# A change to a kernel

A Trainium2 kernel in raw Bass for eight cores. Each change is traced through the code before it is run; then its result is given, and at the end why.

## The inputs

From the reference program:

~~~python
kernel_name = 'mk_macaron_d2_jaxref_r4_f19e78'
~~~

The reference program's inputs, by name, type and shape, before any split over the cores:

~~~text
L0_attn_x: float32 [2, 2048, 256]
L0_attn_q_w: float32 [256, 256]
L0_attn_k_w: float32 [256, 256]
L0_attn_v_w: float32 [256, 256]
L0_attn_Wq: float32 [16, 16, 16]
L0_attn_Wk: float32 [16, 16, 16]
L0_attn_g_w: float32 [256, 256]
L0_attn_g_b: float32 [256]
L0_attn_base_decay_logits: float32 [16, 16]
L0_attn_out_w: float32 [256, 256]
L0_attn_out_b: float32 [256]
L0_attn_ln_g: float32 [256]
L0_attn_ln_b: float32 [256]
L0_ffn_Win: float32 [256, 64]
L0_ffn_bin_: float32 [64]
L0_ffn_W1: float32 [64, 16]
L0_ffn_b1: float32 [64, 16]
L0_ffn_W2: float32 [64, 16]
L0_ffn_b2: float32 [64]
L0_ffn_Wout: float32 [64, 256]
L0_ffn_bout: float32 [256]
L1_attn_Wq: float32 [256, 256]
L1_attn_Wk: float32 [256, 256]
L1_attn_Wv: float32 [256, 256]
L1_attn_Wo: float32 [256, 256]
L1_attn_bo: float32 [256]
L1_ffn_wqkv: float32 [2, 256, 1536]
L1_ffn_q_scale: float32 [2, 64]
L1_ffn_k_scale: float32 [2, 64]
L1_ffn_wo: float32 [2, 512, 256]
L1_ffn_ln_g: float32 [2, 256]
L1_ffn_ln_b: float32 [2, 256]
L1_ffn_w1: float32 [2, 256, 1364]
L1_ffn_b1: float32 [2, 1364]
L1_ffn_w2: float32 [2, 682, 256]
L1_ffn_b2: float32 [2, 256]
~~~

## The kernel

This version passes the check below. Parts that the changes do not touch are left out, as marked.

~~~python
from contextlib import ExitStack
import numpy as np
import concourse.bass as bass
from concourse import mybir
ACT = mybir.ActivationFunctionType
ALU = mybir.AluOpType
AX_X = mybir.AxisListType.X
F32 = mybir.dt.float32
BF16 = mybir.dt.bfloat16
F32R = mybir.dt.float32r
I32 = mybir.dt.int32
P = 128
NCORES = 8
BATCHES = 2
B, T, D = 1, 2048, 256
NT = B * T // P
WT = T // P
# ... lines 18 to 20 left out
NG = NT // G
EPS = 1e-5
QT = 6
QN = QT * P
# ... lines 25 to 30 left out
def pipeline(units, unroll, stages, each_step=None):
    def program(eng):
        last_lag = max(lag for lag, _ in stages)
        for n in range(units + last_lag):
            for lag, stage in stages:
                if 0 <= n - lag < units:
                    stage(n - lag, (n - lag) % unroll)
            if each_step:
                each_step(n)
    return program
def after_first(n):
    return n > 0
def wait_reuse(eng, sem, unit, depth, per=1):
    if unit >= depth:
        eng.wait_ge(sem, (unit - (depth - 1)) * per)
def wait_apart(eng, *waits):
    for sem, count in waits:
        if count > 0:
            eng.wait_ge(sem, count)
# ... lines 50 to 62 left out
    def __init__(self, sb, name, g=G):
# ... lines 64 to 69 left out
    def __init__(self, S, name="ln"):
        self.parts, self.mean_var, self.var_eps, self.rstd = (
            S(f"{name}_{x}") for x in ("parts", "mean_var", "var_eps", "rstd"))
def ln_stats(nc, dve, b, s, x, n, p):
    for j in range(b.g):
        at = (n * b.g + j) * D
        nc.vector.bn_stats(b.parts[:, p, j, :], x[:, at:at + D]).then_inc(s.parts, 1)
# ... lines 77 to 85 left out
def ln_apply(nc, dve, b, s, x, z, n, p, z_ready, slot=None):
    dve.wait_ge(s.rstd, n + 1)
    for j in range(b.g):
        at = (n * b.g + j) * D
        nc.vector.tensor_scalar(z[:, p if slot is None else slot, j, :], x[:, at:at + D], b.mean_var[:, p, j, 0:1],
                                b.rstd[:, p, j:j + 1], ALU.subtract, ALU.mult).then_inc(z_ready, 1)
class KanWeights:
    NF, MT = 64, 8
    LOADS = 6
    def __init__(self, nc, c, c_early, w):
        sb = lambda name, shape, dt=F32: c.enter_context(nc.sbuf_tensor("kan_" + name, shape, dt))
        sb_early = lambda name, shape: c_early.enter_context(nc.sbuf_tensor("kan_" + name, shape, F32))
        NF, MT = self.NF, self.MT
# ... lines 99 to 108 left out
    def load(self, eng, loaded):
        for to, src in self.copies:
            eng.dma_start(to, src).then_inc(loaded, 16)
def token_wise_kan(nc, x, ident, kan, consts, arrived=None, loaded=None, W=None, inner=None, prefetch=None):
    NF, MT = kan.NF, kan.MT
    with ExitStack() as c:
        sb = lambda name, shape, dt=F32: c.enter_context(nc.sbuf_tensor(f"ff{Sems.phases}_{name}", shape, dt))
        ps = lambda name, n: c.enter_context(nc.psum_tensor(f"ff{Sems.phases}_{name}", [P, n, 512], F32))
# ... lines 117 to 129 left out
        ps_t, ps_s, ps_b, ps_g, ps_o = ps("kan_pt", KD), ps("kan_ps", 1), ps("kan_pb", 2), ps("kan_pg", 1), ps("kan_po", 2)
        S = Sems(nc)
# ... lines 132 to 134 left out
        s_done, s_ready, split_a, split_ready = S("s_done"), S("s_ready"), S("split_a"), S("split_ready")
        spread_done, relu_done, g_halves, g_ready = S("spread_done"), S("relu_done"), S("g_done"), S("g_ready")
        out_done, x_done = S("out_done"), S("x_done")
        load = W.attention(S, 0, NG) if W else NoLoad()
# ... lines 139 to 142 left out
        with nc.Block() as block:
# ... lines 144 to 200 left out
            def _(act):
# ... lines 202 to 205 left out
                def turned(n, p):
                    wait_reuse(act, s_done, n, 2)
# ... lines 208 to 210 left out
                def s_out(n, p):
                    act.wait_ge(s_done, n + 1)
                    wait_reuse(act, split_ready, n, 2, 2)
                    nc.scalar.activation(s32[:, p, :], ps_s[:, 0, :], ACT.Identity, bias=b_in).then_inc(s_ready, 1)
                def relus(first, last):
                    def stage(n, p):
                        for j in range(first, last):
# ... lines 218 to 220 left out
                            nc.scalar.activation(h[:, j, :], ps_b[:, j % 2, :], ACT.Relu, bias=b1c[:, j:j + 1],
                                                 scale=w1c[:, j:j + 1]).then_inc(relu_done, 1)
# ... lines 223 to 226 left out
            def _(pe):
# ... lines 228 to 237 left out
                def project(n, p):
# ... lines 239 to 244 left out
                    last.then_inc(s_done, 1)
# ... lines 246 to 285 left out
class MemoryWeights:
    LOADS, SEL_LOADS = 8, 1
    def __init__(self, nc, c, w):
        sb = lambda name, shape, dt=F32: c.enter_context(nc.sbuf_tensor("mem_" + name, shape, dt))
# ... lines 290 to 303 left out
    def load(self, eng, loaded, sel_loaded):
        for to, src in self.copies:
            eng.dma_start(to, src).then_inc(loaded, 16)
        eng.dma_start(*self.sel_copy).then_inc(sel_loaded, 16)
def decay_memory(nc, x, ident, consts, w, loaded, sel_loaded):
    DH = 16
    with ExitStack() as c:
        sb = lambda name, shape, dt=F32: c.enter_context(nc.sbuf_tensor("mem_" + name, shape, dt))
# ... lines 312 to 316 left out
        with ExitStack() as c2:
            sb2 = lambda name, shape, dt=F32: c2.enter_context(nc.sbuf_tensor("mem_" + name, shape, dt))
            ps = lambda name, n: c2.enter_context(nc.psum_tensor("mem_" + name, [P, n, 512], F32))
# ... lines 320 to 336 left out
            with nc.Block() as block:
                @block.sync
                def _(sp):
                    def load_rope(n, p):
                        wait_reuse(sp, roped, n, 2, 8)
                        at = n % (NG // B)
                        sp.dma_start(rope[:, p, :, :], w.rope[:, :, ds(at * GT, GT)]).then_inc(rope_in[p], 16)
# ... lines 344 to 357 left out
                def _(act):
# ... lines 359 to 377 left out
                    def cast_sel(n, p):
                        if n == 0:
                            act.wait_ge(sel_loaded, 16)
                        some = slice(4 * n, 4 * n + 4)
                        nc.scalar.activation(w.sel[:, some, :], w.sel_f[:, some, :], ACT.Identity).then_inc(sel_cast, 1)
# ... lines 383 to 436 left out
                def _(pe):
# ... lines 438 to 477 left out
                    order = []
# ... lines 479 to 491 left out
def memory_scan(nc, q_r, k_g, v_p, decay, w):
    NC = T // GT
    UN = 4 * NC
    with ExitStack() as c:
        sb = lambda name, shape, dt=F32: c.enter_context(nc.sbuf_tensor("scan_" + name, shape, dt))
        ps = lambda name, n: c.enter_context(nc.psum_tensor("scan_" + name, [P, n, 512], F32))
# ... lines 498 to 502 left out
        S = Sems(nc)
# ... lines 504 to 582 left out
def memory_out(nc, x, consts, y, z, w):
    g, BANKS = 2, 4
    ng = NT // g
    with ExitStack() as c:
        sb = lambda name, shape, dt=F32: c.enter_context(nc.sbuf_tensor("mo_" + name, shape, dt))
# ... lines 588 to 590 left out
        ps_o = c.enter_context(nc.psum_tensor("mo_po", [P, BANKS, g * D], F32))
        S = Sems(nc)
        out_done, h_done, t2_done, x_done = (S(name) for name in ("out_done", "h_done", "t2_done", "x_done"))
        s = LnSems(S)
        with nc.Block() as block:
# ... lines 596 to 599 left out
            def _(pe):
                def out(n, p):
                    wait_reuse(pe, h_done, n, BANKS)
                    for j in range(g):
                        for hf in range(2):
                            at = hf * B * T + (n * g + j) * P
# ... lines 606 to 610 left out
            def _(dve):
# ... lines 612 to 625 left out
                def scale(n, p):
# ... lines 627 to 643 left out
MT = 6
# ... lines 645 to 649 left out
        self.size = size
        self.before = [sum(size[:n]) for n in range(len(size) + 1)]
# ... lines 652 to 670 left out
class LateNorm:
# ... lines 672 to 678 left out
    def sides(self, n, j):
        tile = self.groups.before[n] + j
        at = tile_at(self.first + tile)
        return self.inner[:, at:at + P], self.late[:, tile * P:(tile + 1) * P]
    def stats(self, dve, n, p):
        nc, groups = self.nc, self.groups
        dve.wait_ge(self.shifted[n], 32 * groups.size[n])
# ... lines 686 to 691 left out
    def scale(self, pool, n, p):
        ln_scale(self.nc, pool, self.ln, self.s, self.consts, n, p, self.groups.before[n + 1], self.groups.size[n])
class EnterInner:
# ... lines 695 to 706 left out
    def scale(self, pool, n, p):
# ... lines 708 to 716 left out
    def apply(self, act, n, p):
        act.wait_ge(self.shift_ready, n + 1)
        for j in range(self.g):
            at = tile_at(n * self.g + j)
# ... lines 721 to 724 left out
    own, before = n % 3, (n - 1) % 3
    return min(own, before), max(own, before), 2 if n == 0 else 0 if own < before else 1
class WeightLoad:
    COLS, RING = 512, 3
    def __init__(self, nc, S, stage, tag, matrices, steps):
        self.nc, self.stage, self.pieces = nc, stage, []
# ... lines 731 to 740 left out
    def issue(self, sp, n):
        for i, r, _, _, src in self.of_step(n):
            wait_reuse(sp, self.low_ready, i, self.RING)
            sp.dma_start(self.stage[:, r, :], src).then_inc(self.arrived[r], 16)
    def high(self, act, n):
        for i, r, high, _, _ in self.of_step(n):
            act.wait_ge(self.arrived[r], i // self.RING * 16 + 16)
# ... lines 748 to 757 left out
        self.stage = c.enter_context(nc.sbuf_tensor("lw_stage", [P, WeightLoad.RING, WeightLoad.COLS], F32))
# ... lines 759 to 770 left out
def window_attention(nc, inner, ident, consts, w, W, layer, masks, first, nt, skip, late, shifted, groups, norm):
    L_TURN, L_PROJ, L_QK, L_ATT, L_LATE = 0, 1, 2, 3, 4
# ... lines 773 to 775 left out
    with ExitStack() as c:
        sb = lambda name, shape, dt=F32: c.enter_context(nc.sbuf_tensor(tag + name, shape, dt))
# ... lines 778 to 801 left out
        ps = lambda name: c.enter_context(nc.psum_tensor(tag + name, [P, 512], F32))
        ps_qk = [ps("ps_q"), ps("ps_k")]
        ps_s = [ps("ps_s0"), ps("ps_s1")]
# ... lines 805 to 807 left out
        S = Sems(nc)
        load = W.mlp(S, layer, nt - 1)
        table_arrived = [S(f"table_in{i}") for i in range(3)]
        loaded, cleared, table_ready = S("loaded"), S("cleared"), S("table_ready")
# ... lines 812 to 817 left out
        s_done, max_done, nmx_ready, exp_done = S("s_done"), S("max_done"), S("nmx_ready"), S("exp_done")
        rsum_ready, p_turned, pT_ready = S("rsum_ready"), S("p_turned"), S("pT_ready")
        p_ready = [S("p_ready_first"), S("p_ready_second")]
        pv_done, oT_high, oT_low, wo_done, inner_done = (
# ... lines 822 to 828 left out
        with nc.Block() as block:
# ... lines 830 to 856 left out
            def _(pool):
                for part in hT:
                    nc.gpsimd.memset(part[:, 0, 1, 0:1].bitcast(F32), 0.0).then_inc(cleared, 1)
                for part in kT:
                    nc.gpsimd.memset(part[:, :, 2, :].bitcast(F32), 0.0).then_inc(cleared, 1)
                nc.gpsimd.memset(v[:, 3, :], 0.0).then_inc(cleared, 1)
# ... lines 863 to 885 left out
            def _(act):
# ... lines 887 to 894 left out
                def copy_v(n, u):
                    act.wait_ge(v_done, n + 1)
                    wait_reuse(act, pv_done, n - skip, 3, 4)
# ... lines 898 to 904 left out
                def turned_qk(n, u):
                    if n == 0:
                        act.wait_ge(cleared, 5)
                    wait_reuse(act, s_done, n - skip, 1, 2)
# ... lines 909 to 913 left out
                def exps(half):
                    def stage(n, u):
                        act.wait_ge(nmx_ready, (n - skip) * 2 + half + 1)
                        for hd in range(4 * half, 4 * half + 4):
                            nc.scalar.activation(pr[:, hd, :], pr[:, hd, :], ACT.Exp,
                                                 bias=nmx[:, u % 2, hd:hd + 1],
                                                 accum_out=sums[:, u % 2, hd:hd + 1]).then_inc(exp_done, 1)
                    return stage
                def normalise_first(n, u):
                    act.wait_ge(rsum_ready, (n - skip) * 2 + 1)
                    for hd in range(4):
                        nc.scalar.activation(pr[:, hd, :], pr[:, hd, :], ACT.Identity,
                                             scale=rsum[:, u % 2, hd:hd + 1]).then_inc(p_ready[0], 1)
                def p_out(*js):
                    def stage(n, u):
                        for j in js:
                            act.wait_ge(p_turned, (n - skip) * 4 + j + 1)
                            wait_reuse(act, pv_done, (n - skip) * 4 + j, 2)
# ... lines 932 to 934 left out
                def o_high(n, u):
                    act.wait_ge(pv_done, (n - skip) * 4 + 4)
# ... lines 937 to 944 left out
            def _(dve):
# ... lines 946 to 972 left out
                def sum_squares(n, u):
# ... lines 974 to 976 left out
                    nc.vector.reduce_sum(ss[:, u % 2, :], squares[:, :, :].rearrange("p i (h d) -> p (i h) d", h=HL),
                                         AX_X).then_inc(ss_done, 1)
# ... lines 979 to 992 left out
                def mask_max(half):
                    def stage(n, u):
# ... lines 995 to 997 left out
                        dve.wait_ge(s_done, (n - skip) * 2 + half + 1)
                        if n > skip:
                            dve.wait_ge(p_turned, (n - skip - 1) * 4 + 2 * half + 2)
                        for hd in range(4 * half, 4 * half + 4):
                            nc.vector.tensor_tensor_reduce(
                                out=pr[:, hd, :], in0=ps_s[hd % 2][:, hd // 2 % 2 * 256:hd // 2 % 2 * 256 + 256],
                                in1=mask[:, which, :], scale=1.0, scalar=-3.4e38, op0=ALU.add, op1=ALU.max,
                                accum_out=mx[:, u % 2, hd:hd + 1]).then_inc(max_done, 1)
                        dve.wait_ge(max_done, (n - skip) * 8 + 4 * half + 4)
                        some = slice(4 * half, 4 * half + 4)
# ... lines 1008 to 1010 left out
                def invert_sums(half):
                    def stage(n, u):
                        some = slice(4 * half, 4 * half + 4)
                        dve.wait_ge(exp_done, (n - skip) * 8 + 4 * half + 4)
                        nc.vector.reciprocal(rsum[:, u % 2, some], sums[:, u % 2, some]).then_inc(rsum_ready, 1)
                    return stage
                def normalise_second(n, u):
                    dve.wait_ge(rsum_ready, (n - skip) * 2 + 2)
                    for hd in range(4, 8):
                        nc.vector.tensor_scalar(pr[:, hd, :], pr[:, hd, :], rsum[:, u % 2, hd:hd + 1], None,
                                                ALU.mult).then_inc(p_ready[1], 1)
# ... lines 1022 to 1032 left out
            def _(pe):
                def turn_h(n, u):
                    if n > L_LATE + skip:
                        pe.wait_ge(inner_done, n - skip - L_LATE)
# ... lines 1037 to 1042 left out
                def project(i, out, done):
                    def stage(n, u):
                        if i == 0:
                            if n == 0:
                                pe.wait_ge(cleared, 2)
# ... lines 1048 to 1051 left out
                        if i == 2:
                            pe.wait_ge(hT_low, min(n + 2, nt) * 2)
                            wait_reuse(pe, inner_done, n - skip, L_LATE - L_PROJ + 1)
# ... lines 1055 to 1058 left out
                def turn_qk(n, u):
                    pe.wait_ge(qk_ready, n + 1)
                    wait_reuse(pe, qk_low, n, 1, 2)
                    wait_reuse(pe, max_done, n - skip, 1, 8)
# ... lines 1063 to 1067 left out
                def scores(half):
                    def stage(n, u):
                        if half == 0:
                            if n == skip:
                                pe.wait_ge(cleared, 5)
                            pe.wait_ge(qk_low, n * 2 + 2)
                        else:
                            pe.wait_ge(max_done, (n - skip) * 8 + 4)
                        low, high, _ = key_slots(n)
                        for j in range(2 * half, 2 * half + 2):
                            for e in range(2):
                                rows = slice(DL * e, DL * e + DL)
                                at = j % 2 * 256
                                last = add_products(nc, ps_s[e][:, at:at + 256].rearrange("p (s t) -> p s t", s=2), [
                                    (qT[a][rows, j, :], kT[b][rows, j, low:high + 1:high - low, :]) for a, b in PARTS_OF])
                        last.then_inc(s_done, 1)
                    return stage
                def turn_p(*js):
                    def stage(n, u):
                        for j in js:
                            pe.wait_ge(p_ready[j // 2], (n - skip) * 4 + j % 2 * 2 + 2)
# ... lines 1089 to 1091 left out
                            for e in range(2):
                                for slot in range(2):
                                    at = (2 * e + slot) * P
# ... lines 1095 to 1098 left out
                def weigh(*js):
                    def stage(n, u):
                        if js[0] == 0:
                            pe.wait_ge(v_ready, n + 1)
                            wait_reuse(pe, oT_low, n - skip, 1)
                        low, high, _ = key_slots(n)
                        windows = (n, n) if n == 0 else (n, n - 1) if n % 3 == low else (n - 1, n)
                        for j in js:
                            pe.wait_ge(pT_ready, (n - skip) * 4 + j + 1)
                            for slot in range(2):
                                vs = windows[slot] % 4 if n or slot == 0 else 3
                                for e in range(2):
                                    hd = 2 * j + e
                                    last = nc.tensor.matmul(ps_o[DL * e:DL * e + DL, j * P:(j + 1) * P],
                                                            v[:, vs, hd * DL:(hd + 1) * DL], pT[:, j % 2, 2 * e + slot, :],
                                                            start=(slot == 0), stop=(slot == 1))
                            last.then_inc(pv_done, 1)
                    return stage
# ... lines 1117 to 1133 left out
        last = nc.tensor.matmul(out, lhs, rhs, start=(i == 0), stop=(i == len(pairs) - 1))
    return last
def gated_mlp(nc, inner, ident, consts, w, W, layer, following, first, groups, late, norm, finish):
# ... lines 1137 to 1141 left out
    RING = MT + MT // 2
    tag = f"gm{Sems.phases}_"
    with ExitStack() as c:
        sb = lambda name, shape, dt=F32: c.enter_context(nc.sbuf_tensor(tag + name, shape, dt))
        ps = lambda name, n: c.enter_context(nc.psum_tensor(tag + "ps_" + name, [P, n, 512], F32))
# ... lines 1147 to 1157 left out
        S = Sems(nc)
        cols_in = S("cols_in")
        load = W.attention(S, following, ng + 1) if following is not None else NoLoad()
# ... lines 1161 to 1167 left out
        at = lambda n, j: tile_at(first + groups.before[n] + j)
        with nc.Block() as block:
# ... lines 1170 to 1247 left out
            def _(act):
# ... lines 1249 to 1260 left out
                def gelus(first, last):
                    def stage(n, p):
                        for m in range(first, last + 1):
# ... lines 1264 to 1272 left out
                            if m > first:
                                act.wait_ge(u_ready, n * MT + m)
                                if n * MT + m - 1 >= RING:
                                    act.wait_ge(out_done, groups.halves_before[(n * MT + m - 1 - RING) // MT + 1])
# ... lines 1277 to 1282 left out
            def _(pe):
                def turn(n, p):
                    wait_reuse(pe, zT_ready, n, 1, KD)
                    pe.wait_ge(z_ready, 2 * groups.before[n + 1])
                    turn_group(nc, ps_t, z, ident, p, groups.size[n]).then_inc(z_turned, 1)
                def hidden(first, last):
                    def stage(n, p):
                        pe.wait_ge(z_low, n * KD + KD)
                        for m in range(first, last):
                            both = ((1, ps_g, g_done, gelu_ready), (0, ps_a, a_done, u_ready))
                            for which, out, done, read in both if m < MT - 1 else both[:1]:
# ... lines 1294 to 1297 left out
                                at = (which * MT + m) * P
# ... lines 1299 to 1314 left out
HF, DF = 16, 16
NU = B * HF
CUTS = 2
PAIR_ROWS = ((0, 2), (1, 1))
DEPTH_S = DF * sum(many for _, many in PAIR_ROWS)
UPPER = P // 2
class FullWeights:
    def __init__(self, nc, c):
        self.wo = c.enter_context(nc.sbuf_tensor("full_wo", [P, KD, D], F32))
        self.bo = c.enter_context(nc.sbuf_tensor("full_bo", [P, D], F32))
def attention_inputs(nc, x, x_own, ident, consts, w, q_parts, k_parts, v_all, x_dram, x_stored, own, full, wo_in):
    rows_own, rows_dram = own
    tiles = [G] * NG + [QG] * (QT // QG)
    units = len(tiles)
    before = [sum(tiles[:u]) for u in range(units + 1)]
# ... lines 1330 to 1332 left out
    PAIRS = NT // 2
    with ExitStack() as c:
        sb = lambda name, shape, dt=F32: c.enter_context(nc.sbuf_tensor("ai_" + name, shape, dt))
        ps = lambda name, n: c.enter_context(nc.psum_tensor("ai_ps_" + name, [P, n, 512], F32))
# ... lines 1337 to 1342 left out
        S = Sems(nc)
# ... lines 1344 to 1352 left out
        with nc.Block() as block:
            @block.sync
            def _(sp):
# ... lines 1356 to 1359 left out
                def store(u, p):
                    to, at = (k_parts, first_col(u)) if is_key(u) else (q_parts, first_col(u) - T)
                    for m in range(2):
                        sp.wait_ge(low_ready, u * 2 + m + 1)
                        for part in range(CUTS):
                            sp.dma_start(to[8 * m:8 * m + 8, part, :, at:at + width(u)],
                                         parts[:, p, m, part, 0:width(u)].bitcast(F32)).then_inc(stored[p][m], 16)
                pipeline(units, 2, [(0, store)])(sp)
# ... lines 1368 to 1371 left out
            def _(pool):
                def scale(u, p):
                    ln_scale(nc, pool, ln, s, consts, u, p, before[u + 1], tiles[u])
                def gather(u, p):
# ... lines 1376 to 1378 left out
                    for t in range(2 * u, min(2 * u + 2, QT)):
# ... lines 1380 to 1382 left out
                pipeline(units, 2, [(0, scale), (0, gather)])(pool)
            @block.scalar
            def _(act):
# ... lines 1386 to 1397 left out
                def v_out(pair):
                    to_v = v_all[:, :].rearrange("p (h t d) -> p t h d", h=HF, t=WT)
                    act.wait_ge(v_done, pair + 1)
                    for j in range(2):
                        nc.scalar.activation(to_v[:, 2 * pair + j, :, :],
                                             ps_v[:, pair % 2, j * D:(j + 1) * D].rearrange("p (h d) -> p h d", h=HF),
                                             ACT.Identity).then_inc(v_ready, 1)
                pipeline(units, 2, [(1, turned), (2, tops), (2, early_pair(v_out))])(act)
                for pair in range(EARLY, PAIRS):
                    v_out(pair)
            @block.vector
            def _(dve):
                def statistics(u, p):
                    if u == NG:
                        dve.wait_ge(gathered, 16 * QT)
# ... lines 1413 to 1423 left out
                def cut(u, p):
                    for m in range(2):
                        at = u * 2 + m
                        dve.wait_ge(top_ready, at + 1)
                        top, low = (parts[:, p, m, i, 0:width(u)] for i in range(CUTS))
                        nc.vector.tensor_tensor(low, ps_q[:, 2 * p + m, 0:width(u)], top,
                                                ALU.subtract).then_inc(low_ready, 1)
                pipeline(units, 2, [(1, normalise), (0, statistics), (3, cut)])(dve)
            @block.tensor
            def _(pe):
# ... lines 1434 to 1445 left out
                            last = nc.tensor.matmul(ps_q[:, 2 * p + m, 0:width(u)],
                                                    wp[:, k, 1 if is_key(u) else 0, m * P:(m + 1) * P],
                                                    zT[:, k, first_col(u):first_col(u) + width(u)],
                                                    start=(k == 0), stop=(k == KD - 1))
                        last.then_inc(qk_done, 1)
                def v_products(pair):
                    if pair >= 2:
                        pe.wait_ge(v_ready, (pair - 1) * 2)
                    for j in range(2):
                        for k in range(KD):
                            last = nc.tensor.matmul(ps_v[:, pair % 2, j * D:(j + 1) * D],
                                                    zT[:, k, (2 * pair + j) * P:(2 * pair + j + 1) * P], wp[:, k, 2, :],
                                                    start=(k == 0), stop=(k == KD - 1))
                    last.then_inc(v_done, 1)
                pipeline(units, 2, [(1, turn), (2, products), (2, early_pair(v_products))])(pe)
                for pair in range(EARLY, PAIRS):
                    v_products(pair)
        S.close()
EARLY = 4
def early_pair(each):
    def stage(u, p):
        if 2 <= u < 2 + EARLY:
            each(u - 2)
    return stage
def attention_heads(nc, ident, q_parts, k_parts, v_all, o_all):
# ... lines 1471 to 1486 stand in the diff
        num = sb("num", [P, QH])
# ... lines 1488 to 1495 stand in the diff
        cleared, va_ready, m_done, max_done = (S(y) for y in ("cleared", "va_ready", "m_done", "max_done"))
        top_ready = S("top_ready")
        m2_high, m2_low, m2T_ready, m_placed = S("m2_high"), S("m2_low"), S("m2T_ready"), S("m_placed")
# ... lines 1499 to 1505 stand in the diff
                def load(n, u, at, arrived):
                    for part, many in PAIR_ROWS:
                        rows = slice(at, at + DF * many)
                        sp.dma_start(k_st[rows, u, :], k_parts[n, 0:many, :, :].rearrange("i d t -> (i d) t")).then_inc(
                            arrived, 16)
                        sp.dma_start(q_st[rows, u, :], q_parts[n, part, :, :].unsqueeze(0).to_broadcast(
# ... lines 1512 to 1523 stand in the diff
                    for a in range(4):
                        sp.dma_start(q_st[DEPTH_S:DEPTH_S + CUTS, u, :].rearrange(
                            "p (t a j) -> p t a j", t=QT, a=4)[:, :, a, :],
                            m2T[32 * a:32 * a + CUTS, :, :]).then_inc(m_placed, 16)
                pipeline(NU, 2, [(2, load_exp), (0, load_max), (2, place_max)])(sp)
            @block.gpsimd
            def _(pool):
                for i, (area, value) in enumerate(((m2[:, :, :].bitcast(F32), 0.0), (k_st[32:64, :, :], 1.0), (va[:, :, :, :], 1.0))):
                    if i:
                        pool.wait_ge(cleared, i)
                    nc.gpsimd.memset(area, value).then_inc(cleared, 1)
                pool.wait_ge(cleared, 3)
                def copy_v(n, u):
                    wait_apart(pool, (pv_done, (n - 1) * (WT // 2)))
                    nc.gpsimd.tensor_copy(va[:, u, :, 0:DF], v_all[:, n * (WT * DF):(n + 1) * (WT * DF)].rearrange(
                        "p (t d) -> p t d", t=WT)).then_inc(va_ready, 1)
                def finish_eps(n, u):
                    pool.wait_ge(sum_done, n + 1)
                    nc.gpsimd.tensor_scalar(den[:, 0, :, :], o_sum[:, :, :, DF], 1e-8, None, ALU.add).then_inc(den_step, 1)
                def finish(n, u):
                    pool.wait_ge(den_step, n * 2 + 2)
                    to = o_all[:, :].rearrange("p (c j r) -> p j c r", c=2, j=3)[:, :, :, n * DF:(n + 1) * DF]
                    nc.gpsimd.tensor_tensor(to, o_sum[:, :, :, 0:DF], den[:, 1, :, :].unsqueeze(3).to_broadcast([P, 3, 2, DF]),
                                            ALU.mult).then_inc(o_done, 1)
                pipeline(NU, 2, [(L_EXP, copy_v), (L_OUT, finish_eps), (L_OUT, finish)])(pool)
# ... lines 1549 to 1572 stand in the diff
                def finish_sum(n, u):
                    dve.wait_ge(num_turned, n + 1)
                    wait_reuse(dve, o_done, n, 1)
                    nc.vector.tensor_copy(o_odd[:, :, :, :], turned[:, :, 1, :, 0:DF + 1]).then_inc(odd_done, 1)
                    dve.wait_ge(odd_done, n + 1)
                    nc.vector.tensor_tensor(o_sum[:, :, :, :], turned[:, :, 0, :, 0:DF + 1], o_odd[:, :, :, :],
                                            ALU.add).then_inc(sum_done, 1)
                def finish_inverse(n, u):
                    dve.wait_ge(den_step, n * 2 + 1)
                    nc.vector.reciprocal(den[:, 1, :, :], den[:, 0, :, :]).then_inc(den_step, 1)
# ... lines 1583 to 1595 stand in the diff
                    dve.wait_ge(m2_high, n + 1)
                    nc.vector.scalar_tensor_tensor(m2[:, :, 1], mtop[:, u, :], -1.0, m2[:, :, 0], ALU.mult,
                                                   ALU.subtract).then_inc(m2_low, 1)
                def turn_max(n, u):
                    dve.wait_ge(m2_low, n + 1)
# ... lines 1601 to 1609 stand in the diff
                    t, ch = divmod(i, KC)
# ... lines 1611 to 1630 stand in the diff
                    def stage(n, u):
# ... lines 1632 to 1643 stand in the diff
                def turn_out(n, u):
                    pe.wait_ge(num_ready, n + 1)
                    for j in range(3):
# ... lines 1647 to 1664 stand in the diff
    with ExitStack() as c:
        sb = lambda name, shape, dt=F32: c.enter_context(nc.sbuf_tensor("ao_" + name, shape, dt))
        ps = lambda name, n: c.enter_context(nc.psum_tensor("ao_ps_" + name, [P, n, 512], F32))
        wo, bo = full.wo, full.bo
        oT = sb("oT", [P, 2, KD, 2 * P])
        out = sb("out", [P, 4, 2 * D])
        ps_t, ps_o = ps("t", 2 * KD), ps("o", 2 * B)
        S = Sems(nc)
        enter = EnterInner(nc, sb, S, x, inner, consts, 2)
        keep = sb("keep", [P, 1])
        keep_in = S("keep_in")
        o_turned, oT_ready, out_done, out_ready, x_done = (
            S(y) for y in ("o_turned", "oT_ready", "out_done", "out_ready", "x_done"))
        with nc.Block() as block:
            @block.sync
            def _(sp):
                sp.dma_start(keep[:, :], keep_first).then_inc(keep_in, 16)
            @block.gpsimd
            def _(pool):
                enter.clear()
                pipeline(QT // 2, 2, [(0, lambda n, p: enter.scale(pool, n, p))])(pool)
            @block.tensor
            def _(pe):
                pe.wait_ge(wo_in, 32)
                def turn(n, p):
                    wait_reuse(pe, oT_ready, n, 2, KD)
                    for j in range(2 * B):
                        for k in range(KD):
                            at = (n * 2 * B + j) * D + k * P
                            last = nc.tensor.transpose(ps_t[:, p * KD + k, j * P:(j + 1) * P], o_all[:, at:at + P],
                                                       ident[:, :])
                    last.then_inc(o_turned, 1)
                def project(n, p):
                    pe.wait_ge(oT_ready, n * KD + KD)
                    wait_reuse(pe, out_ready, n, 2, B)
                    for b in range(B):
                        for t in range(2):
                            at = (t * B + b) * P
                            for k in range(KD):
                                last = nc.tensor.matmul(ps_o[:, p * B + b, t * D:(t + 1) * D], oT[:, p, k, at:at + P],
                                                        wo[:, k, :], start=(k == 0), stop=(k == KD - 1))
                        last.then_inc(out_done, 1)
                pipeline((QT // 2), 2, [(1, project), (0, turn)])(pe)
            @block.scalar
            def _(act):
# ... lines 1710 to 1714 left out
                pipeline((QT // 2), 2, [(0, turned), (1, lambda n, p: enter.apply(act, n, p))])(act)
            @block.vector
            def _(dve):
                dve.wait_ge(wo_in, 32)
                def add(n, p):
# ... lines 1720 to 1726 left out
                    for b in range(B):
                        xs = x[:, (b * WT + n * 2) * D:(b * WT + n * 2 + 2) * D]
# ... lines 1729 to 1733 left out
                pipeline(QT // 2, 2, [(0, add), (0, enter_stats)])(dve)
# ... lines 1735 to 1739 left out
def build(nc, ins, out):
    Sems.phases = 0
    x_stored, out_stored = nc.alloc_semaphore("x_stored"), nc.alloc_semaphore("out_stored")
    with ExitStack() as c:
        rows_own = c.enter_context(nc.sbuf_tensor("rows_own", [P, QT], I32))
        ident = c.enter_context(nc.sbuf_tensor("identity", [P, P], F32))
        consts = c.enter_context(nc.sbuf_tensor("consts", [P, 3, 16], F32))
        x = c.enter_context(nc.sbuf_tensor("x_tiles", [P, NT * D], F32))
# ... lines 1748 to 1750 left out
        q_parts = nc.dram_tensor("q_parts", [NU, CUTS, DF, QN], F32).ap()
        k_parts = nc.dram_tensor("k_parts", [NU, CUTS, DF, T], F32).ap()
        c_memory = c.enter_context(ExitStack())
        kan = KanWeights(nc, c, c_memory, of("k_"))
        memory = MemoryWeights(nc, c_memory, of("m_"))
        S_memory, S = Sems(nc), Sems(nc)
# ... lines 1757 to 1759 left out
        with nc.Block() as block:
# ... lines 1761 to 1768 left out
            def _(act):
                kan.load(act, kan_loaded)
# ... lines 1771 to 1775 left out
        token_wise_kan(nc, x, ident, kan, consts, arrived, kan_loaded,
                       prefetch=lambda sp: memory.load(sp, memory_loaded, sel_loaded))
# ... lines 1778 to 1781 left out
        W = LocalWeights(nc, c, of("l_"))
        inner = c.enter_context(nc.sbuf_tensor("inner", [P, (NT + 1) * D], F32))
# ... lines 1784 to 1786 left out
        x_own = c.enter_context(nc.sbuf_tensor("x_own", [P, QT * D], F32))
        with ExitStack() as c_full:
            o_all = c_full.enter_context(nc.sbuf_tensor("o_all", [P, QT * D], F32))
            v_all = c_full.enter_context(nc.sbuf_tensor("v_all", [P, NU * WT * DF], F32))
# ... lines 1791 to 1798 left out
        local_transformer(nc, x_own, inner, ident, consts, {**of("l_"), "table": ins["l_table_own"]}, W,
                          [ins["l_mask_own"], ins["l_mask"]], QT, HALO_TILES, OWN_GROUPS, rows(out), out_stored, False)
# ... lines 1801 to 1818 left out
def memory_arrays(q_w, k_w, v_w, Wq, Wk, g_w, g_b, base_decay_logits, out_w, out_b, ln_g, ln_b):
    proj = np.stack([by_block(a.T) for a in (q_w, k_w, v_w, g_w)], 2)
    rank = np.zeros((P, 8, P), np.float32)
    for m, (w, hf) in enumerate(((Wq, 0), (Wq, 1), (Wk, 0), (Wk, 1))):
        for h in range(8):
            at = slice(16 * h, 16 * h + 16)
# ... lines 1825 to 1848 left out
    last = 5 * P
# ... lines 1850 to 1868 left out
def rotary_table(first, tiles):
# ... lines 1870 to 1877 left out
    scale = base[None, :] ** power[:, None]
    scale = np.concatenate([scale, scale], 1)
# ... lines 1880 to 1887 left out
    own, before = np.where(j <= i, 0, far), np.where(j >= i, 0, far)
# ... lines 1889 to 1932 left out
~~~

## The check

Each version is built for the chip and then run in the instruction-level simulator with its race detector on. The run must end, and the outputs must be finite and agree with the reference within bounds. A version can fail by a data race, a semaphore race, a deadlock, NaN or inf, wrong values, a read of memory that it has not written, or a refusal by the build. The simulator fills memory that was never written with NaN and refuses most reads of bytes that still belong to an earlier tile.

## Change 1, to the kernel above

~~~diff
--- before.py
+++ after.py
@@ -1471,16 +1471,18 @@
     COLS = 512
     KC = T // COLS
     QH = QN // 2
-    NM = QT * KC
+    NM, PAIRS = QT * KC, QT * KC // 2
+    NX = WT * QN // COLS
     PM = 8
+    RING = PM * QN // COLS
     EXP_ROWS, MAX_ROWS = slice(0, DEPTH_S + CUTS), slice(UPPER, UPPER + DEPTH_S)
     with ExitStack() as c:
         sb = lambda name, shape, dt=F32: c.enter_context(nc.sbuf_tensor("ah_" + name, shape, dt))
         q_st = sb("q_st", [P, 2, QN])
         k_st = sb("k_st", [P, 2, T])
         va = sb("va", [P, 2, WT, 32])
-        pm = sb("pm", [P, PM, QN])
-        mpart = sb("mpart", [P, 2, QT, KC])
+        pm = sb("pm", [P, PM * QN])
+        mpart = sb("mpart", [P, 2, QT, KC // 2])
         mtop = sb("mtop", [P, 2, QT])
         m2 = sb("m2", [P, QT, 32], F32R)
         m2T = sb("m2T", [P, QT, 32])
@@ -1488,8 +1490,8 @@
         o_sum = sb("o_sum", [P, 3, 2, DF + 1])
         o_odd = sb("o_odd", [P, 3, 2, DF + 1])
         den = sb("den", [P, 2, 3, 2])
-        ps_m = [c.enter_context(nc.psum_tensor(f"ah_ps_m{i}", [P, COLS], F32)) for i in range(3)]
-        ps_s = [c.enter_context(nc.psum_tensor(f"ah_ps_s{i}", [P, 2, COLS], F32)) for i in range(2)]
+        ps_m = [c.enter_context(nc.psum_tensor(f"ah_ps_m{i}", [P, 2, COLS], F32)) for i in range(2)]
+        ps_s = [c.enter_context(nc.psum_tensor(f"ah_ps_s{i}", [P, COLS], F32)) for i in range(3)]
         ps_o = c.enter_context(nc.psum_tensor("ah_ps_o", [P, COLS], F32))
         S = Sems(nc)
         max_in, exp_in = [S(f"max_in{i}") for i in range(2)], [S(f"exp_in{i}") for i in range(2)]
@@ -1499,7 +1501,7 @@
         s_done, p_ready, pv_done, num_ready = (S(y) for y in ("s_done", "p_ready", "pv_done", "num_ready"))
         num_turned, odd_done, sum_done, den_step, o_done = S("num_turned"), S("odd_done"), S("sum_done"), S("den_step"), S("o_done")
         L_MAX, L_PLACE, L_EXP, L_LATE, L_OUT = 0, 1, 1, 2, 2
-        LATE = 6
+        LATE = 9
         with nc.Block() as block:
             @block.sync
             def _(sp):
@@ -1512,12 +1514,12 @@
                             [many, DF, QN])).then_inc(arrived, 16)
                         at += DF * many
                 def load_max(n, u):
+                    wait_reuse(sp, m_done, n, 2, PAIRS)
+                    load(n, u, UPPER, max_in[u])
+                def load_exp(n, u):
                     if n == 0:
                         sp.wait_ge(cleared, 3)
-                    wait_reuse(sp, m_done, n, 2, NM)
-                    load(n, u, UPPER, max_in[u])
-                def load_exp(n, u):
-                    wait_reuse(sp, s_done, n, 2, WT)
+                    wait_reuse(sp, s_done, n, 2, NX)
                     load(n, u, 0, exp_in[u])
                 def place_max(n, u):
                     sp.wait_ge(m2T_ready, n + 1)
@@ -1549,24 +1551,26 @@
             @block.scalar
             def _(act):
                 def max_high(n, u):
+                    if n == 0:
+                        act.wait_ge(cleared, 3)
                     act.wait_ge(top_ready, n + 1)
                     wait_reuse(act, m2T_ready, n, 1)
                     nc.scalar.activation(m2[:, :, 0], mtop[:, u, :], ACT.Identity, scale=-1.0).then_inc(m2_high, 1)
                 def exps(first, last):
                     def stage(n, u):
                         for i in range(first, last):
-                            act.wait_ge(s_done, n * WT + i + 1)
-                            wait_apart(act, (pv_done, (n * WT + i - PM) // 2 + 1))
-                            nc.scalar.activation(pm[:, i % PM, :].rearrange("p (a t) -> p a t", a=2),
-                                                 ps_s[i % 2][:, :, 0:QH], ACT.Exp, scale=DF ** -0.5).then_inc(p_ready, 1)
+                            act.wait_ge(s_done, n * NX + i + 1)
+                            wait_apart(act, (pv_done, (n * NX + i - RING) // 3 + 1))
+                            nc.scalar.activation(pm[:, i % RING * COLS:(i % RING + 1) * COLS], ps_s[i % 3][:, :], ACT.Exp,
+                                                 scale=DF ** -0.5).then_inc(p_ready, 1)
                     return stage
                 def numerators(n, u):
                     act.wait_ge(pv_done, (n + 1) * (WT // 2))
                     wait_reuse(act, num_turned, n, 1)
                     nc.scalar.activation(num[:, :], ps_o[:, 0:QH], ACT.Identity).then_inc(num_ready, 1)
-                pipeline(NU, 2, [(L_LATE, exps(WT - LATE, WT - LATE + 1)), (L_PLACE, max_high),
-                                 (L_LATE, exps(WT - LATE + 1, WT)), (L_EXP, exps(0, 2)), (L_OUT, numerators),
-                                 (L_EXP, exps(2, WT - LATE))])(act)
+                pipeline(NU, 2, [(L_LATE, exps(NX - LATE, NX - LATE + 1)), (L_PLACE, max_high),
+                                 (L_LATE, exps(NX - LATE + 1, NX)), (L_EXP, exps(0, 3)), (L_OUT, numerators),
+                                 (L_EXP, exps(3, NX - LATE))])(act)
             @block.vector
             def _(dve):
                 turned = ps_o[:, 0:QH].rearrange("p (j e c r) -> p j e c r", j=3, e=2, c=2)
@@ -1583,13 +1587,15 @@
                 def maxima(first, last):
                     def stage(n, u):
                         for i in range(first, last):
-                            dve.wait_ge(m_done, n * NM + i + 1)
+                            dve.wait_ge(m_done, n * PAIRS + i + 1)
                             if i == 0:
                                 wait_reuse(dve, top_ready, n, 2)
-                            nc.vector.reduce_max(mpart[:, u, i // KC, i % KC:i % KC + 1], ps_m[i % 3][:, :], AX_X).then_inc(max_done, 1)
+                            nc.vector.reduce_max(mpart[:, u, i // 2, i % 2:i % 2 + 1],
+                                                 ps_m[i % 2][:, :, :].rearrange("p a k -> p (a k)"),
+                                                 AX_X).then_inc(max_done, 1)
                     return stage
                 def top(n, u):
-                    dve.wait_ge(max_done, n * NM + NM)
+                    dve.wait_ge(max_done, n * PAIRS + PAIRS)
                     wait_reuse(dve, m2_low, n, 2)
                     nc.vector.reduce_max(mtop[:, u, :], mpart[:, u, :, :], AX_X).then_inc(top_ready, 1)
                 def max_low(n, u):
@@ -1601,9 +1607,9 @@
                     wait_reuse(dve, m_placed, n, 1, 4 * 16)
                     nc.vector.transpose(m2T[:, :, :].rearrange("p t j -> p (t j)"),
                                         m2[:, :, :].rearrange("p t j -> p (t j)").bitcast(F32)).then_inc(m2T_ready, 1)
-                pipeline(NU, 2, [(L_MAX, maxima(0, 2)), (L_PLACE, max_low), (L_PLACE, turn_max), (L_MAX, maxima(2, 14)),
-                                 (L_OUT, finish_sum), (L_MAX, maxima(14, 18)), (L_OUT, finish_inverse),
-                                 (L_MAX, maxima(18, NM)), (L_MAX, top)])(dve)
+                pipeline(NU, 2, [(L_MAX, maxima(0, 1)), (L_PLACE, max_low), (L_PLACE, turn_max), (L_MAX, maxima(1, 7)),
+                                 (L_OUT, finish_sum), (L_MAX, maxima(7, 9)), (L_OUT, finish_inverse),
+                                 (L_MAX, maxima(9, PAIRS)), (L_MAX, top)])(dve)
             @block.tensor
             def _(pe):
                 def for_max(i):
@@ -1611,20 +1617,26 @@
                     def stage(n, u):
                         if i == 0:
                             pe.wait_ge(max_in[u], (n // 2 + 1) * 16 * 2 * len(PAIR_ROWS))
-                        wait_reuse(pe, max_done, n * NM + i, 3)
-                        nc.tensor.matmul(ps_m[i % 3][:, :], q_st[MAX_ROWS, u, t * P:(t + 1) * P].bitcast(F32R),
-                                         k_st[MAX_ROWS, u, ch * COLS:(ch + 1) * COLS].bitcast(F32R), start=True,
-                                         stop=True).then_inc(m_done, 1)
-                    return stage
-                def for_exp(t):
+                        if i % 2 == 0:
+                            wait_reuse(pe, max_done, n * PAIRS + i // 2, 2)
+                        mm = nc.tensor.matmul(ps_m[i // 2 % 2][:, i % 2, :], q_st[MAX_ROWS, u, t * P:(t + 1) * P].bitcast(F32R),
+                                              k_st[MAX_ROWS, u, ch * COLS:(ch + 1) * COLS].bitcast(F32R), start=True, stop=True)
+                        if i % 2 == 1:
+                            mm.then_inc(m_done, 1)
+                    return stage
+                def for_exp(i):
                     def stage(n, u):
-                        if t == 0:
+                        if i == 0:
                             pe.wait_ge(exp_in[u], (n // 2 + 1) * 16 * 2 * len(PAIR_ROWS))
                             pe.wait_ge(m_placed, (n + 1) * 4 * 16)
-                        wait_reuse(pe, p_ready, n * WT + t, 2)
-                        for a in range(2):
-                            last = nc.tensor.matmul(ps_s[t % 2][:, a, 0:QH], k_st[EXP_ROWS, u, t * P:(t + 1) * P].bitcast(F32R),
-                                                    q_st[EXP_ROWS, u, a * QH:(a + 1) * QH].bitcast(F32R), start=True, stop=True)
+                        wait_reuse(pe, p_ready, n * NX + i, 3)
+                        at = 0
+                        while at < COLS:
+                            t, q = divmod(i * COLS + at, QN)
+                            size = min(COLS - at, QN - q)
+                            last = nc.tensor.matmul(ps_s[i % 3][:, at:at + size], k_st[EXP_ROWS, u, t * P:(t + 1) * P].bitcast(F32R),
+                                                    q_st[EXP_ROWS, u, q:q + size].bitcast(F32R), start=True, stop=True)
+                            at += size
                         last.then_inc(s_done, 1)
                     return stage
                 def weigh(pair):
@@ -1632,12 +1644,12 @@
                         if pair == 0:
                             pe.wait_ge(va_ready, n + 1)
                             wait_reuse(pe, sum_done, n, 1)
-                        pe.wait_ge(p_ready, n * WT + 2 * pair + 2)
+                        pe.wait_ge(p_ready, n * NX + 3 * pair + 3)
                         for t in (2 * pair, 2 * pair + 1):
                             for a in range(2):
                                 at = 32 * (2 * (t % 2) + a)
                                 last = nc.tensor.matmul(ps_o[at:at + 32, 0:QH], va[:, u, t, :],
-                                                        pm[:, t % PM, a * QH:(a + 1) * QH],
+                                                        pm[:, t % PM * QN + a * QH:t % PM * QN + (a + 1) * QH],
                                                         start=(pair == 0), stop=(pair == WT // 2 - 1))
                         last.then_inc(pv_done, 1)
                     return stage
@@ -1647,18 +1659,16 @@
                         last = nc.tensor.transpose(ps_o[:, j * P:(j + 1) * P], num[:, j * P:(j + 1) * P], ident[:, :])
                     last.then_inc(num_turned, 1)
                 order = []
-                for j in range(WT):
-                    t = (j - LATE) % WT
+                for j in range(NX):
+                    i = (j - LATE) % NX
                     lag = L_EXP if j >= LATE else L_LATE
-                    some = list(range(j * NM // WT, (j + 1) * NM // WT))
-                    order += [(lag, for_exp(t)), (L_MAX, for_max(some[0]))]
-                    if t in (0, 1):
-                        order.append((L_OUT, weigh(WT // 2 - 2 + t)))
-                    if t == 2:
+                    order += [(lag, for_exp(i)), (L_MAX, for_max(j))]
+                    if i >= 8 and i % 3 == 2:
+                        order.append((lag, weigh((i - 8) // 3)))
+                    if i in (1, 2):
+                        order.append((L_OUT, weigh(WT // 2 - 3 + i)))
+                    if i == 4:
                         order.append((L_OUT, turn_out))
-                    if t >= 4 and t % 2 == 0:
-                        order.append((lag, weigh(t // 2 - 2)))
-                    order += [(L_MAX, for_max(i)) for i in some[1:]]
                 pipeline(NU, 2, order)(pe)
         S.close()
 def attention_out(nc, x, inner, ident, consts, full, wo_in, o_all, keep_first):
~~~

### Trace

1. Hunks in order.
 - Constants: PAIRS = 12, NX = 16·768/512 = 24, RING = 8·768/512 = 12. `pm` becomes flat [P, 6144], and `mpart` becomes [P, 2, 6, 2].
 - PSUM: `ps_m` goes from three one-bank tensors to two two-bank tensors. `ps_s` goes from two two-bank to three one-bank.
 - `LATE` goes from 6 to 9.
 - Sync: the `cleared` wait moves from `load_max` to `load_exp`. Reuse counts become PAIRS and NX.
 - Scalar: `max_high` gains a `cleared` wait, `exps` works on 512-column chunks, and the pipeline is recut.
 - Vector: `maxima` reduces two banks at once, `top` counts PAIRS, and the pipeline is recut.
 - Tensor: `for_max` counts per pair, `for_exp` per chunk, the `weigh` wait and `pm` slice change, and `order` is rebuilt.

2. PSUM space. Before: 3 + 4 + 1 = 8 banks. After: 2·2 + 3·1 + 1 = 8. Each tensor is a whole number of 2 KiB banks. In SBUF `pm` keeps 24 KiB and `mpart` shrinks, so space closes.

3. The moved `cleared` wait. The gpsimd memsets cover `m2`, `k_st[32:64]` and `va`.
 - `load_max` writes `k_st` and `q_st` rows 64..111. These are disjoint from rows 32..63, so it can run early.
 - `load_exp` writes rows 0..47 and overlaps 32..47. Its n == 0 call waits for `cleared` 3, and later calls follow on the same queue. Rows 48..49 keep 1.0. `for_exp` reads them after `exp_in`, whose DMAs were issued behind that wait.
 - Does anything touch `m2` before its memset? The first writer is `max_high`, with `act.wait_ge(cleared, 3)`. `max_low` waits `m2_high`, and `turn_max` waits `m2_low`, so columns 2..31 are ordered transitively.
 - `va` is filled by gpsimd after its own `pool.wait_ge(cleared, 3)`.

4. Load reuse. `load_max(2)` waits `m_done` ≥ 12, which is all of unit 0, since only odd `for_max` indices increment (12 per unit). `load_exp(2)` waits `s_done` ≥ 24, all 24 `for_exp` stages of unit 0. `place_max(2)` follows on that queue, so rows 48..49 of `q_st` are free too.

5. `for_max` against `maxima`.
 - n=0: i=0 and 1 write banks 0 and 1 of `ps_m[0]`, i=2 and 3 write `ps_m[1]`. i=4 waits `max_done` ≥ 2−1 = 1, which is the reduction of pair 0. i=22 is pair 11 and waits 10, so pair 9 is done.
 - Unit 1, i=0: v=12 waits 11, so pair 10 (same tensor) is read. 12 is even, so parity holds across units.
 - The increment sits on the second matmul only. The Trainium skill's TensorE page states that MATMULs complete in program order, so m_done covers both banks.
 - Reading: pair i waits n·12+i+1. The operand is 1024 contiguous fp32 over two banks. The skill's page on advanced details allows one instruction to read several banks on trn2. The reduction has a single PSUM input.
 - Index: pair i holds matmuls 2i and 2i+1, whose t = i//2, matching `mpart[:, u, i // 2, i % 2]`. `top` reduces the last axis of size 2 to [P, 6], after `max_done` reaches n·12+12.
 - `mpart` reuse: `top_ready` reuse at i=0 still covers unit n−2.

6. `for_exp` splits.
 - i=0: t=0, q=0, size 512.
 - i=1: t=0, q=512, size 256, then t=1, q=0, size 256.
 - i=2: t=1, q=256, size 512.
 - i=23: flat column 11776 gives t=15, q=256, size 512, ending exactly at 12288.
 Every column of the bank is written. In i=1 the second `start=True` clears the bits of the bank, but the skill's PSUM page says the data stays readable and nothing accumulates. Both matmuls use rows 0..49, so they share one row tile. `for_max` rows 64..111 target other banks.

7. `ps_s` reuse. v waits `p_ready` ≥ v−2, meaning exp v−3 is done; v=3 waits 1. 24 is divisible by 3, so `i % 3` is continuous across units. `exps` waits `s_done` v+1. Closed by the reuse depth 3.

8. `pm` ring. Chunk i lands at (i%12)·512, and tile t is read at (t%8)·768. 12·512 = 8·768 = 6144, and a unit is two full rings. `weigh(pair)` reads flat 1536·pair to 1536·pair+1535, which is chunks 3·pair..3·pair+2; the wait 3·pair+3 matches. For pair 7: slots 6 and 7, columns 4608..6143, chunks 21..23.
 Overwriting: chunk 12 waits pv_done ≥ 1, chunk 14 waits 1, chunk 15 waits 2. Chunk 0 of unit 1 (v=24) waits 5, so pair 4 is done. Units hold 8 pairs and 24 chunks, so division by 3 remains global. For v = 11, (−1)//3+1 = 0, so there is no wait. All match.

9. Rebuilt order in one step. j=0..8 gives i=15..23 with lag 2. j=9..23 gives i=0..14 with lag 1. Weighs: i=8,11,14 give 0,1,2 (lag 1), i=17,20,23 give 3,4,5 (lag 2), i=1,2 give 6,7 (lag 2), and `turn_out` comes at j=13. All eight pairs appear once, in order. `weigh(0)` of the next unit is at j=17, after `turn_out`.

10. Can these queues lock?
 - Scalar runs exp 15, `max_high`, 16..23, 0..2, `numerators`, 3..14. Tensor i=18 needs exp 15, and i=19 needs exp 16, behind `max_high`. `max_high` needs only `top` of the preceding step, the earlier `turn_max` and, at n == 0, `cleared` 3. Free.
 - Chunk 21 needs `weigh(3)` at j=2. Chunk 3 of the next unit needs `weigh(5)` at j=8. Chunk 6 needs `weigh(6)` at j=10, chunk 9 `weigh(7)` at j=11, chunk 12 `weigh(0)` at j=17. Tensor's i=8 needs only exp 5, so it gets there.
 - `weigh(7)` needs exp 23, issued before exps 0..2. `numerators` needs `weigh(7)`. Before `turn_out`, tensor needs i=4, hence exp 1, which precedes `numerators`.
 - Vector: `maxima(1, 7)` needs matmuls through 13, issued at j=13 just before `turn_out`. `finish_sum` then meets `num_turned`. Tensor's pair 8 at j=16 needs pair 6 reduced, ahead of `finish_sum`; `weigh(0)` at j=17 needs `sum_done`, which is reachable. `finish_inverse` waits only on gpsimd's `finish_eps`; pair 10 at j=20 needs pair 8, reduced before it.
 - `turn_max(n)` needs `m_placed` of n−1. That sync work needs `m_done` and `s_done` from earlier steps. `load_exp(n)` needs units up to n−2 finished, reached at j=8 one step earlier. No cycle.

11. First and last steps. Step 0 holds only lag-0 work. In step 1 the tensor queue reaches `for_exp(0)` at j=9, and sync has issued `load_max(0)` and `load_max(1)`, which do not wait, then `load_exp(0)`. `place_max(0)` sits behind `load_max(2)`, which needs `m_done` 12 from step 0. In step 17 only lag 2 remains: chunks 15..23, weighs 3..7, `turn_out`, `finish_sum` and `finish_inverse` all have producers.

12. `ps_o`. `weigh(0)` waits `sum_done` of the previous unit, after vector's last read. `turn_out` waits `num_ready`, after scalar's read. No two engines share a bank at once there. In `ps_s` and `ps_m` the reader's bank differs from the bank being written, by steps 5 and 7.

13. Weighing. No fault was found in counts, banks, ring arithmetic or queue order. The riskiest new access is the exp write into the 12-chunk ring over bytes read by `weigh`. It is closed by `wait_apart(act, (pv_done, (n * NX + i - RING) // 3 + 1))`. The next riskiest is the early `m2` write, closed by the new `cleared` wait. The forecast is a pass.

Verdict before the run: it passes the check (chance of passing: 92 in 100).

### Result

The version passed the check. It also gave the right result on a Trainium2 chip.

## Why change 1 passed

A near version failed with a data race:

~~~text
RaceCondition: Single-core race (core 0)
WRITE(ah_m2) without proper synchronization with prior op WRITE(ah_m2) which is Pool instruction #393, but this WRITE is only synchronized with Pool instructions through #392.
Prior Instruction I-16591 :  PL Memset out=[dt.float32@ah_m2_set:[[192, 128], [1, 192]]] mode=Const constant=0  update:S[cleared_16]++1
Current Instruction I-16694 : ACT Activation wait:S[top_ready_16]>=1 out=[dt.float32r@ah_m2_set:[[192, 128], [32, 6]]] in=[dt.float32@ah_mtop_set:[[12, 128], [1, 6]], 0, -1, 0] func=ActivationFunctionType.Identity  update:S[m2_high_16]++1
~~~

From that version to this one:

~~~diff
--- before.py
+++ after.py
@@ -1552,4 +1552,6 @@
             def _(act):
                 def max_high(n, u):
+                    if n == 0:
+                        act.wait_ge(cleared, 3)
                     act.wait_ge(top_ready, n + 1)
                     wait_reuse(act, m2T_ready, n, 1)
~~~

The place most easily broken is the first write of `m2`. The before version held `load_max` behind `sp.wait_ge(cleared, 3)`. Every later link (`max_in`, `for_max`, `m_done`, `maxima`, `top_ready`, `max_high`) therefore followed the Pool memsets transitively. Change 1 moves that wait to `load_exp`, so `load_max` starts freely. That is sound for its own rows: it writes 64..111 and the `k_st` memset covers 32..63. But `top_ready` no longer says anything about Pool.

The passing version closes this in `max_high`: `if n == 0:` / `act.wait_ge(cleared, 3)`. `max_low` and `turn_max` inherit the order through `m2_high` and `m2_low`.

The near version differs only by those two lines. Its message names the pair: a Pool Memset of `ah_m2_set`, constant 0, that updates `cleared_16`, and an ACT Activation with scale -1 waiting only for `top_ready_16` >= 1, synchronized with Pool through #392 while the memset is #393. The deciding rule comes from the message: a write needs a synchronization path from the prior write on the other engine. The overview skill page agrees that engines synchronize only through semaphores.

The other risks also hold: the 12-chunk `pm` ring, and pairs alternating over two `ps_m` tensors.

The trace in hindsight. Step 3 decided it. It asked what touches `m2` before its memset, named `max_high` as first writer and quoted `act.wait_ge(cleared, 3)`. It did not spell out that the old order ran through `load_max`, and step 13 ranked this access second, behind the `pm` ring; the near run shows that the line is needed. The recount agrees: chunk 24 waits `pv_done` 5, pair 12 waits `max_done` 11, and chunk 23 ends at column 12288. The result settles the queue-order doubts of steps 10 and 11 for this program, and the chip run gave the right result. No step rested on left-out lines.

To carry over. When a wait is moved off the head of a chain, list every buffer that the chain ordered transitively, here the `m2` memset, and check that each first access on another engine has its own path to the producer.
